# A change to a kernel

A Trainium2 kernel in raw Bass. Each change is traced through the code before it is run; then its result is given, and at the end why.

## The inputs

From the reference program:

~~~python
kernel_name = 'mk_xattn_ffn_d1_seqx_r8_0a059a'
~~~

The reference program's inputs, by name, type and shape:

~~~text
x: float32 [4, 256, 256]
ctx_1024: float32 [4, 256, 128]
L0_xattn_in_proj_w: float32 [256, 128]
L0_xattn_conv_w: float32 [256, 4]
L0_xattn_conv_b: float32 [256]
L0_xattn_x_proj_w: float32 [40, 256]
L0_xattn_dt_proj_w: float32 [256, 8]
L0_xattn_dt_proj_b: float32 [256]
L0_xattn_A_log: float32 [256, 16]
L0_xattn_D: float32 [256]
L0_ffn_Wg: float32 [256, 8]
L0_ffn_w1: float32 [8, 256, 1024]
L0_ffn_w2: float32 [8, 1024, 256]
~~~

## The kernel

This version passes the check below. Parts that the changes do not touch are left out, as marked.

~~~python
from contextlib import ExitStack
import numpy as np
import concourse.bass as bass
from concourse import mybir
F32 = mybir.dt.float32
F32R = mybir.dt.float32r
BF16 = mybir.dt.bfloat16
U32 = mybir.dt.uint32
ALU = mybir.AluOpType
ACT = mybir.ActivationFunctionType
AX = mybir.AxisListType
P = 128
B, L, DM = 4, 256, 256
DC = 128
DI, DS, TAPS, DR = 256, 16, 4, 8
EC = DI // P
T = B * L
TILES = T // P
HALVES = 2
HT = T // HALVES
HTILES = HT // P
HB = B // HALVES
NE, TOPK, DFF = 8, 2, 1024
CAP = (5 * T * TOPK // NE + 3) // 4
SLOTS = NE * CAP
ET = (CAP + P - 1) // P
EROWS = [min(P, CAP - t * P) for t in range(ET)]
FC = DFF // P
KC = DM // P
ROW = DM + 2
# ... lines 31 to 37 stand in the diff
BC = 2 * DS
# ... lines 39 to 47 stand in the diff
        def alloc(stack, name, shape, dt=F32):
            return stack.enter_context(nc.sbuf_tensor(name, shape, dt))
        def sb(name, shape, dt=F32):
            return alloc(ctx, name, shape, dt)
        cst = sb("cst", [P, NCONST])
        ident = cst[:, CID:CID + P]
        ch = sb("ch", [P, EC, NCH])
        x1 = sb("x1", [P, TILES, DM])
        wgs = sb("wgs", [P, KC, NE])
# ... lines 57 to 60 left out
        anegs = sb("anegs", [P, EC, DS])
# ... lines 62 to 64 left out
        onesf = sb("onesf", [P, P])
# ... lines 66 to 71 left out
        rz = sb("rz", [P, TILES])
        nmz = sb("nmz", [P, TILES])
        vx = sb("vx", [P, TILES])
        rx = sb("rx", [P, TILES])
        nmx = sb("nmx", [P, TILES])
# ... lines 77 to 84 left out
        cum = sb("cum", [P, HTILES, NE])
# ... lines 86 to 92 left out
        def sm(name, shape, dt=F32):
            return alloc(scan_mem, name, shape, dt)
        xnat = sm("xnat", [P, TILES, DM])
# ... lines 96 to 101 stand in the diff
        u = sm("u", [P, EC, T])
        delta = sm("delta", [P, EC, T])
        du = sm("du", [P, EC, T])
# ... lines 105 to 118 stand in the diff
        w2lo = sb("w2lo", [P, FC, DM], F32R)
        xe = sb("xe", [P, ET, ROW])
        xthi = sb("xthi", [P, KC, SLOTS], F32R)
# ... lines 122 to 125 left out
        eo = sb("eo", [P, ET, DM])
        resl = sb("resl", [P, TOPK, TILES, DM])
        ps = ctx.enter_context(nc.psum_tensor("ps", [P, 8, HT], F32))
# ... lines 129 to 141 stand in the diff
            "res_in0 res_in1 res_in2 res_in3 sum_done out_done dve_step").split()}
        block = ctx.enter_context(nc.Block())
        @block.sync
        def _(sp):
            sp.dma_start(inps[:], inproj_t).then_inc(s["inp_in"], 16)
            for hb in range(HALVES):
                sp.dma_start(ctxs[:, halves(hb)], ctx_t[:, halves(hb)]).then_inc(s[f"ctx_in{hb}"], 16)
            sp.dma_start(xnat[:], x).then_inc(s["x_in"], 16)
            sp.dma_start(cst[:], consts).then_inc(s["small_in"], 16)
# ... lines 151 to 187 left out
        def _(pool):
# ... lines 189 to 191 left out
            nc.gpsimd.memset(fill[:, 0:DM + 1], 0.0)
            nc.gpsimd.memset(fill[:, DM + 1:ROW], DROPPED).then_inc(s["fill_made"], 1)
            pool.sem_inc(s["dbu_done"], 2)
# ... lines 195 to 204 stand in the diff
                nc.gpsimd.tensor_tensor(dbu[par][:], du[:, :, halves(hb)],
                                        bsb[par][:, None, :].to_broadcast([P, EC, HT]), ALU.mult
                                        ).then_inc(s["dbu_done"], 1)
            def row_rstd(hb):
                tiles = slice(hb * HTILES, (hb + 1) * HTILES)
                pool.wait_ge(s["ln_var"], hb + 1)
# ... lines 211 to 233 stand in the diff
            send(0)
            row_rstd(1)
            send(1)
# ... lines 237 to 247 left out
            for e in range(NE):
                pool.wait_ge(s["w2_in"], 16 * (e + 1))
                for m in range(WP):
                    fs = slice(m * FP, (m + 1) * FP)
                    pool.wait_ge(s["w2hi_done"], WP * e + m + 1)
                    nc.gpsimd.tensor_tensor(w2lo[:, fs, :], w2raw[:, fs, :], w2hi[:, fs, :].bitcast(F32),
                                            ALU.subtract).then_inc(s["w2lo_done"], 1)
                if e >= 1:
                    send_results(e - 1)
# ... lines 257 to 294 stand in the diff
                    nc.scalar.activation(spr[hb][:, c, :], v, ACT.Relu, bias=ch[:, c, DTB:DTB + 1]
                                         ).then_inc(s["sp_relu"], 1)
# ... lines 297 to 307 stand in the diff
                nc.scalar.activation(bsb[par][:], ps[:, BBANK, :], ACT.Copy).then_inc(s["b_done"], 1)
            def decay(g, par):
# ... lines 310 to 367 stand in the diff
                act.wait_ge(s["h_psum"], FC * e)
                nc.scalar.activation(w1hi[:, :, cols], w1raw[:, :, cols], ACT.Copy
                                     ).then_inc(s["w1hi_done"], 1)
            def split_w2(e, m):
# ... lines 372 to 374 left out
                nc.scalar.activation(w2hi[:, fs, :], w2raw[:, fs, :], ACT.Copy).then_inc(s["w2hi_done"], 1)
# ... lines 376 to 382 left out
            def gated_rows(e):
                act.wait_ge(s["r_psum"], e + 1)
                act.wait_ge(s["res_out"], 16 * ET * e)
                for t in range(2):
                    nc.scalar.activation(eo[:, t, :], ps[:, 6, t * DM:(t + 1) * DM], ACT.Copy,
                                         scale=gates[:, bass.ds(e * ET + t, 1), 0]).then_inc(s["r_act"], 1)
            def expert(e, first, last):
# ... lines 390 to 400 left out
                nc.scalar.activation(eot[:], ps[:, 4:6, 0:CAP], ACT.Copy).then_inc(s["o_done"], 1)
# ... lines 402 to 407 left out
            expert(NE - 1, False, True)
            gated_rows(NE - 1)
# ... lines 410 to 437 stand in the diff
                for n in range(4):
                    j, c = 2 * m + n // 2, n % 2
                    ins = nc.tensor.transpose(
                        ps[:, m % 2, n * P:(n + 1) * P],
                        zs[:, (j // 2) * 2 + c, (j % 2) * P:(j % 2 + 1) * P], ident)
                ins.then_inc(s["zt_psum"], 1)
            def b_cast(hb, g, n):
                pe.wait_ge(s["b_done"], g)
                nc.tensor.matmul(ps[:, BBANK, :], sels[:, bass.ds(n * P, P)], stack[:, halves(hb)],
                                 start=True, stop=True).then_inc(s["b_psum"], 1)
            def c_cast(hb, g, n):
                pe.wait_ge(s["mult_done"], g + 2)
                nc.tensor.matmul(ps[:, CBANK, :], sels[:, bass.ds((DS + n) * P, P)], stack[:, halves(hb)],
                                 start=True, stop=True).then_inc(s["c_psum"], 1)
            def state_sum(g, par, last=False):
                pe.wait_ge(s["mult_done"], g + 3)
                for t in range(HTILES):
                    for c in range(EC):
# ... lines 456 to 479 stand in the diff
                    last = nc.tensor.matmul(before[:, t:HTILES, :], ones[:], mh[:, 0:HTILES - t, :],
                                            start=False, stop=False, skip_group_check=True)
                for j in range(hb * HTILES):
# ... lines 483 to 551 stand in the diff
            pe.wait_ge(s["lg_done"], 2)
            counts(1)
# ... lines 554 to 615 left out
        def _(dve):
            steps = [0]
            def link(ins):
# ... lines 619 to 624 stand in the diff
            link(ins)
            for j in range(TILES):
# ... lines 627 to 647 stand in the diff
            dve.wait_ge(s["wg_psum"], 1)
# ... lines 649 to 692 stand in the diff
                dve.wait_ge(s["dbu_done"], g + 3)
                nc.vector.tensor_tensor_scan(h[par][:].rearrange("p c t -> p (c t)"),
                                             da[par].rearrange("p c t -> p (c t)"),
                                             dbu[par][:].rearrange("p c t -> p (c t)"), 0.0,
                                             ALU.mult, ALU.add).then_inc(s["scan_done"], 1)
            def mult(g, par):
                dve.wait_ge(s["scan_done"], g + 3)
                dve.wait_ge(s["c_psum"], g + 1)
                dve.wait_ge(s["ysum_done"], g + 1)
                nc.vector.tensor_tensor(hc[par][:], h[par][:],
                                        ps[:, CBANK:CBANK + 1, :].to_broadcast([P, EC, HT]),
                                        ALU.mult).then_inc(s["mult_done"], 1)
            def steps_of(g0, lo, hi):
                with dve.Fori(lo, hi) as i:
                    scan(g0 + 2 * i + 1, 1)
# ... lines 708 to 721 stand in the diff
                for j in range(hb * HTILES, (hb + 1) * HTILES):
                    ins = nc.vector.bn_stats(stats[:, j, :], x1[:, j, :])
# ... lines 724 to 727 left out
                nc.vector.tensor_scalar(vx[:, tiles], mvx[:, tiles, 1], EPS, None, ALU.add
                                        ).then_inc(s["ln_var"], 1)
            def choose(hb):
                tiles = slice(hb * HTILES, (hb + 1) * HTILES)
# ... lines 732 to 755 left out
            def place(hb):
                tiles = slice(hb * HTILES, (hb + 1) * HTILES)
                dve.wait_ge(s["top_exp"], hb + 1)
                link(nc.vector.tensor_reduce(rsum[:, tiles], etop[:, tiles, :], AX.X, ALU.add))
                link(nc.vector.reciprocal(rsum[:, tiles], rsum[:, tiles]))
                nc.vector.tensor_tensor(xrow[:, tiles, :, DM], etop[:, tiles, 0:TOPK],
                                        rsum[:, tiles, None].to_broadcast([P, HTILES, TOPK]), ALU.mult
                                        ).then_inc(s["gates_done"], 1)
                dve.wait_ge(s["pos_done"], hb + 1)
                link(nc.vector.tensor_tensor(ohc[:, tiles, :, :], oh[:, tiles, :, :],
                                             cum[:, :, None, :].to_broadcast([P, HTILES, TOPK, NE]), ALU.mult))
                link(nc.vector.tensor_reduce(pos[:, tiles, :], ohc[:, tiles, :, :], AX.X, ALU.add))
                link(nc.vector.scalar_tensor_tensor(out=slot[:, tiles, :], in0=topf[:, tiles, :],
                                                    scalar=float(CAP), in1=pos[:, tiles, :],
                                                    op0=ALU.mult, op1=ALU.add))
                link(nc.vector.tensor_scalar(pos[:, tiles, :], pos[:, tiles, :], float(CAP), DROPPED,
                                             ALU.is_ge, ALU.mult))
# ... lines 773 to 794 stand in the diff
            def low_w1(e, m):
                cols = slice(m * FP * P, (m + 1) * FP * P)
                dve.wait_ge(s["w1hi_done"], WP * e + m + 1)
                nc.vector.tensor_tensor(w1lo[:, :, cols], w1raw[:, :, cols], w1hi[:, :, cols].bitcast(F32),
                                        ALU.subtract).then_inc(s["w1lo_done"], 1)
            def rows_lo(e):
                slots = bass.ds(e * CAP, CAP)
                dve.wait_ge(s["xe_in"], 32 * (e + 1))
                for t0, t1, rows in ((0, 2, P), (2, 3, EROWS[2])):
                    tiles = bass.ds(e * ET + t0, t1 - t0)
# ... lines 805 to 839 left out
            for q in range(4):
                tiles = slice(2 * q, 2 * q + 2)
# ... lines 842 to 845 left out
def kernel(x, ctx_1024, L0_xattn_in_proj_w, L0_xattn_conv_w, L0_xattn_conv_b, L0_xattn_x_proj_w,
# ... lines 847 to 850 left out
    from concourse.bass_utils import run_bass_kernel_spmd
    def by_chunk(a):
# ... lines 853 to 859 stand in the diff
    consts[:, CTRI:CTRI + P] = np.triu(np.ones((P, P)), 1)
    for j in range(TILES):
# ... lines 862 to 864 left out
    sel = np.zeros((3, BC, BC, P), ml_dtypes.bfloat16)
    for n in range(BC):
        sel[:, n, n, :] = 1.0
    arrays = {
        "x": by_chunk(np.asarray(x).reshape(T, DM)),
        "ctx_t": np.asarray(ctx_1024).reshape(T, DC).T,
# ... lines 871 to 876 stand in the diff
        "w2": np.asarray(L0_ffn_w2).reshape(NE, FC, P, DM).transpose(0, 2, 1, 3),
        "consts": consts,
# ... lines 879 to 881 left out
    ins, feed = {}, {}
    for name, a in arrays.items():
        a = np.ascontiguousarray(a)
        feed["in_" + name] = a
        ins[name] = nc.dram_tensor("in_" + name, a.shape, mybir.dt.from_np(a.dtype), kind="ExternalInput").ap()
    out = nc.dram_tensor("out", [T, DM], F32, kind="ExternalOutput").ap()
    build(nc, out=out, **ins)
    r = run_bass_kernel_spmd(nc, [feed], core_ids=[0])
    return r.results[0]["out"].reshape(B, L, DM)
~~~

## The check

Each version is built for the chip and then run in the instruction-level simulator with its race detector on. The run must end, and the outputs must be finite and agree with the reference within bounds. A version can fail by a data race, a semaphore race, a deadlock, NaN or inf, wrong values, a read of memory that it has not written, or a refusal by the build. The simulator fills memory that was never written with NaN and refuses most reads of bytes that still belong to an earlier tile.

## Change 1, to the kernel above

~~~diff
--- before.py
+++ after.py
@@ -31,7 +31,7 @@
 NROWS = T * TOPK
 DROPPED = 8192.0
 EPS = 1e-5
-CW, CB, DTB, DSK, ALOG, NCH = 0, TAPS, TAPS + 1, TAPS + 2, TAPS + 3, TAPS + 3 + DS
+CB, DTB, DSK, ALOG, NCH = 0, 1, 2, 3, 3 + DS
 CID, CTRI, CDST = 0, P, 2 * P
 CIOTA = CDST + TILES * TOPK
 NCONST = CIOTA + NE
@@ -39,9 +39,11 @@
 XPC = 3 * BC + DR
 WP = 4
 FP = FC // WP
+DTBANK = [2, 0]
+ROUTE, COUNT = 2, 7
 def halves(hb):
     return slice(hb * HT, (hb + 1) * HT)
-def build(nc, x, ctx_t, inproj_t, xproj_t, dtproj_t, chan, wg, w1, w2, consts, sel, out):
+def build(nc, x, ctx_t, inproj_t, xproj_t, dtproj_t, conv_w, chan, wg, w1, w2, consts, sel, out):
     xe_dram = nc.dram_tensor("expert_rows", [SLOTS, ROW], F32, kind="Internal").ap()
     res_dram = nc.dram_tensor("result_rows", [NROWS, DM], F32, kind="Internal").ap()
     with ExitStack() as ctx:
@@ -96,6 +98,8 @@
         zst = sm("zst", [P, TILES, DM])
         xrow = sm("xrow", [P, TILES, TOPK, ROW])
         inps = sm("inps", [P, DI])
+        cwb = sm("cwb", [P, TAPS, DI])
+        ctxs = sm("ctxs", [P, T])
         xps = sm("xps", [P, EC, XPC])
         dtps = sm("dtps", [3 * BC + DR, DI])
         dtlo = sm("dtlo", [3 * BC + DR, T])
@@ -105,14 +109,15 @@
         sels = sm("sels", [3 * BC, BC * P], BF16)
         stack = sm("stack", [3 * BC, T], BF16)
         rest = sm("rest", [3 * BC, HT])
+        zs = sm("zs", [P, TILES, DM])
         spr = [sm(f"spr{i}", [P, EC, HT]) for i in range(HALVES)]
+        spe1 = sm("spe1", [P, EC, HT])
+        spl1 = sm("spl1", [P, EC, HT])
         bsb = [sm(f"bsb{i}", [P, HT]) for i in range(2)]
         dbu = [sm(f"dbu{i}", [P, EC, HT]) for i in range(2)]
         h = [sm(f"h{i}", [P, EC, HT]) for i in range(2)]
         hc = [sm(f"hc{i}", [P, EC, HT]) for i in range(2)]
-        ctxs = du[:, 0, :]
-        zs = delta[:].rearrange("p e (j d) -> p (e j) d", d=DM)
-        conv, spe, spl = h, hc, dbu
+        spe, spl = [hc[0], spe1], [dbu[0], spl1]
         xnt = spr[0]
         scan_mem.close()
         w2hi = sb("w2hi", [P, FC, DM], F32R)
@@ -129,13 +134,14 @@
         y = ps[:, 0:2, :].rearrange("p b (t e) -> p (b t) e", e=DI)
         da = [ps[:, 2:4, :], ps[:, 4:6, :]]
         CBANK, BBANK = 6, 7
+        LBANK = [BBANK, 4]
         s = {n: ctx.enter_context(nc.semaphore(n)) for n in (
             "ctx_in0 ctx_in1 inp_in x_in small_in sel_in w1_in w2_in xe_in fill_made xe_filled res_filled "
             "z_stats z_rstd z_scale zs_done zt_psum zt_done wg_psum wg_done "
-            "xin_psum conv_first conv_done u_done xp_psum dtlo_done hi_done stack_done "
-            "dt_psum sp_abs sp_exp sp_relu sp_ln delta_done du_done a_exp a_done "
+            "cw_in ch_in cw_done conv_psum u_done xp_psum dtlo_done hi_done stack_done "
+            "dt_psum sp_abs sp_exp sp_relu sp_sum sp_ln delta_done du_done a_exp a_done "
             "b_psum b_done c_psum da_done scan_done dbu_done mult_done ysum_done "
-            "x1_done ln_var ln_rstd ln_scale xn_done xt_psum xt_done lg_psum lg_done top_sub top_exp "
+            "y_used x1_done ln_var ln_rstd ln_scale xn_done xt_psum xt_done lg_psum lg_done top_sub top_exp "
             "multi_done pos_psum pos_done gates_done slots_done scattered "
             "w1hi_done w1lo_done w2hi_done w2lo_done xet_psum xthi_done xtlo_done meta_done "
             "h_psum hthi_done htlo_done o_psum o_done r_psum r_act r_dve res_out "
@@ -195,10 +201,17 @@
             pool.wait_ge(s["z_stats"], 1)
             pool.wait_ge(s["fill_made"], 1)
             nc.gpsimd.tensor_tensor(rz[:], vz[:], nhalf[:], ALU.pow).then_inc(s["z_rstd"], 1)
-            for hb in range(HALVES):
-                pool.wait_ge(s["delta_done"], EC * (hb + 1))
-                nc.gpsimd.tensor_tensor(du[:, :, halves(hb)], delta[:, :, halves(hb)], u[:, :, halves(hb)],
-                                        ALU.mult).then_inc(s["du_done"], 1)
+            def max_plus_exp(hb):
+                for c in range(EC):
+                    pool.wait_ge(s["sp_relu"], hb * EC + c + 1)
+                    pool.wait_ge(s["sp_exp"], hb * EC + c + 1)
+                    nc.gpsimd.tensor_tensor(spr[hb][:, c, :], spr[hb][:, c, :], spe[hb][:, c, :], ALU.add
+                                            ).then_inc(s["sp_sum"], 1)
+            def delta_u(hb):
+                for c in range(EC):
+                    pool.wait_ge(s["delta_done"], EC * hb + c + 1)
+                    nc.gpsimd.tensor_tensor(du[:, c, halves(hb)], delta[:, c, halves(hb)],
+                                            u[:, c, halves(hb)], ALU.mult).then_inc(s["du_done"], 1)
             def step(hb, g, par):
                 pool.wait_ge(s["b_done"], g + 1)
                 pool.wait_ge(s["scan_done"], g + 1)
@@ -211,23 +224,33 @@
                 nc.gpsimd.tensor_tensor(rx[:, tiles], vx[:, tiles], nhalf[:, tiles], ALU.pow
                                         ).then_inc(s["ln_rstd"], 1)
             def send(hb):
-                pool.wait_ge(s["xn_done"], hb + 1)
                 pool.wait_ge(s["gates_done"], hb + 1)
                 pool.wait_ge(s["slots_done"], hb + 1)
                 for j in range(hb * HTILES, (hb + 1) * HTILES):
+                    pool.wait_ge(s["xn_done"], j + 1)
                     for k in range(TOPK):
                         nc.gpsimd.indirect_dma_start(
                             xe_dram, bass.IndirectOffsetOnAxis(ap=sloti[:, j, k:k + 1], axis=0),
                             xrow[:, j, k, :], None, bounds_check=SLOTS - 1, oob_is_err=False
                         ).then_inc(s["scattered"], 16)
-            pool.wait_ge(s["du_done"], HALVES)
-            with pool.Fori(0, DS // 2) as i:
+            max_plus_exp(0)
+            delta_u(0)
+            pool.wait_ge(s["du_done"], EC)
+            step(0, 0, 0)
+            step(0, 1, 1)
+            max_plus_exp(1)
+            with pool.Fori(1, 3) as i:
                 for par in range(2):
                     step(0, 2 * i + par, par)
-            step(1, DS, 0)
-            step(1, DS + 1, 1)
+            delta_u(1)
+            with pool.Fori(3, DS // 2) as i:
+                for par in range(2):
+                    step(0, 2 * i + par, par)
+            pool.wait_ge(s["du_done"], EC * HALVES)
+            for n in range(4):
+                step(1, DS + n, n % 2)
             row_rstd(0)
-            with pool.Fori(1, DS // 2) as i:
+            with pool.Fori(2, DS // 2) as i:
                 for par in range(2):
                     step(1, DS + 2 * i + par, par)
             pool.wait_ge(s["xe_filled"], 16)
@@ -257,38 +280,29 @@
             send_results(NE - 1)
         @block.scalar
         def _(act):
-            act.dma_start(ch[:], chan).then_inc(s["small_in"], 16)
+            act.dma_start(cwb[:], conv_w[None, :, :].to_broadcast([P, TAPS, DI])).then_inc(s["cw_in"], 16)
+            act.dma_start(ch[:], chan).then_inc(s["ch_in"], 16)
             act.dma_start(xps[:], xproj_t).then_inc(s["small_in"], 16)
-            act.wait_ge(s["small_in"], 80)
-            for hb in range(HALVES):
-                for c in range(EC):
-                    act.wait_ge(s["xin_psum"], hb * EC + c + 1)
-                    nc.scalar.activation(conv[hb][:, c, :], ps[:, 2 + hb * EC + c, :], ACT.Identity,
-                                         bias=ch[:, c, CB:CB + 1], scale=ch[:, c, CW + TAPS - 1:CW + TAPS]
-                                         ).then_inc(s["conv_first"], 1)
-            for hb in range(HALVES):
-                for c in range(EC):
-                    act.wait_ge(s["conv_done"], hb * EC + c + 1)
-                    nc.scalar.activation(u[:, c, halves(hb)], conv[hb][:, c, :], ACT.Silu
-                                         ).then_inc(s["u_done"], 1)
+            def conv_silu(hb):
+                for c in range(EC):
+                    act.wait_ge(s["conv_psum"], hb * EC + c + 1)
+                    nc.scalar.activation(u[:, c, halves(hb)], ps[:, 2 + hb * EC + c, :], ACT.Silu,
+                                         bias=ch[:, c, CB:CB + 1]).then_inc(s["u_done"], 1)
             def parts(hb):
                 act.wait_ge(s["xp_psum"], hb + 1)
-                nc.scalar.activation(dtlo[3 * BC:3 * BC + DR, halves(hb)], ps[3 * BC:3 * BC + DR, 6 + hb, :],
+                nc.scalar.activation(dtlo[3 * BC:3 * BC + DR, halves(hb)], ps[3 * BC:3 * BC + DR, 6, :],
                                      ACT.Copy).then_inc(s["dtlo_done"], 1)
-                nc.scalar.activation(stack[:, halves(hb)], ps[0:3 * BC, 6 + hb, :], ACT.Copy
+                nc.scalar.activation(stack[:, halves(hb)], ps[0:3 * BC, 6, :], ACT.Copy
                                      ).then_inc(s["hi_done"], 1)
-            parts(0)
-            act.wait_ge(s["z_scale"], 1)
-            for j in range(TILES):
-                ins = nc.scalar.activation(zs[:, j, :], xnat[:, j, :], ACT.Silu,
-                                           bias=nmz[:, j:j + 1], scale=rz[:, j:j + 1])
-            ins.then_inc(s["zs_done"], 1)
-            parts(1)
-            nc.scalar.activation(anegs[:], ch[:, :, ALOG:ALOG + DS], ACT.Exp).then_inc(s["a_exp"], 1)
-            for hb in range(HALVES):
+            def z_silu(tiles):
+                for j in tiles:
+                    ins = nc.scalar.activation(zs[:, j, :], xnat[:, j, :], ACT.Silu,
+                                               bias=nmz[:, j:j + 1], scale=rz[:, j:j + 1])
+                ins.then_inc(s["zs_done"], 1)
+            def softplus(hb):
                 for c in range(EC):
                     q = hb * EC + c
-                    v = ps[:, 2 + q, :]
+                    v = ps[:, DTBANK[hb] + c, :]
                     act.wait_ge(s["dt_psum"], q + 1)
                     nc.scalar.activation(spe[hb][:, c, :], v, ACT.Abs, bias=ch[:, c, DTB:DTB + 1]
                                          ).then_inc(s["sp_abs"], 1)
@@ -297,11 +311,19 @@
                     act.wait_ge(s["sp_abs"], q + 1)
                     nc.scalar.activation(spe[hb][:, c, :], spe[hb][:, c, :], ACT.Exp, scale=-1.0
                                          ).then_inc(s["sp_exp"], 1)
-            for hb in range(HALVES):
                 for c in range(EC):
                     act.wait_ge(s["sp_exp"], hb * EC + c + 1)
                     nc.scalar.activation(spl[hb][:, c, :], spe[hb][:, c, :], ACT.Ln, bias=1.0
                                          ).then_inc(s["sp_ln"], 1)
+            act.wait_ge(s["ch_in"], 16)
+            conv_silu(0)
+            act.wait_ge(s["z_scale"], 1)
+            z_silu(range(0, 4))
+            parts(0)
+            z_silu(range(4, 8))
+            nc.scalar.activation(anegs[:], ch[:, :, ALOG:ALOG + DS], ACT.Exp).then_inc(s["a_exp"], 1)
+            softplus(0)
+            conv_silu(1)
             def b_copy(g, par):
                 act.wait_ge(s["b_psum"], g + 1)
                 act.wait_ge(s["dbu_done"], g + 1)
@@ -310,58 +332,69 @@
                 hb, n = g // DS, g % DS
                 act.wait_ge(s["scan_done"], g + 1)
                 for c in range(EC):
+                    if g == 0:
+                        act.wait_ge(s["delta_done"], c + 1)
                     nc.scalar.activation(
                         da[par][:, c, :].rearrange("p (b l) -> p b l", b=HB)[:, :, 1:L],
                         delta[:, c, halves(hb)].rearrange("p (b l) -> p b l", b=HB)[:, :, 1:L],
                         ACT.Exp, scale=anegs[:, c, n:n + 1]).then_inc(s["da_done"], 1)
-            def x1_turned(hb, c):
-                act.wait_ge(s["xt_psum"], KC * hb + c + 1)
-                nc.scalar.activation(xnt[:, c, :], ps[:, BBANK - (hb * (1 - c)), :], ACT.Copy
-                                     ).then_inc(s["xt_done"], 1)
+            def x1_turned(hb, m):
+                act.wait_ge(s["xt_psum"], 2 * hb + m + 1)
+                nc.scalar.activation(xnt[:, :, m * 2 * P:(m + 1) * 2 * P],
+                                     ps[:, BBANK - hb * (1 - m), :].rearrange("p (c t) -> p c t", c=KC),
+                                     ACT.Copy).then_inc(s["xt_done"], 1)
             def logits_out(hb):
                 act.wait_ge(s["lg_psum"], hb + 1)
                 nc.scalar.activation(lg[:, hb * HTILES:(hb + 1) * HTILES, :],
-                                     ps[:, BBANK, 0:HTILES * NE].rearrange("p (t e) -> p t e", e=NE),
+                                     ps[:, LBANK[hb], 0:HTILES * NE].rearrange("p (t e) -> p t e", e=NE),
                                      ACT.Copy).then_inc(s["lg_done"], 1)
             def counts_out(hb):
                 act.wait_ge(s["pos_psum"], hb + 1)
-                nc.scalar.activation(cum[:], ps[:, BBANK, 0:HTILES * NE].rearrange("p (t e) -> p t e", e=NE),
+                nc.scalar.activation(cum[:], ps[:, LBANK[hb], 0:HTILES * NE].rearrange("p (t e) -> p t e", e=NE),
                                      ACT.Copy).then_inc(s["pos_done"], 1)
-            def normalise(hb):
-                act.wait_ge(s["ln_scale"], hb + 1)
-                for j in range(hb * HTILES, (hb + 1) * HTILES):
-                    ins = nc.scalar.activation(xrow[:, j, :, 0:DM],
-                                               x1[:, j:j + 1, :].to_broadcast([P, TOPK, DM]), ACT.Identity,
-                                               bias=nmx[:, j:j + 1], scale=rx[:, j:j + 1])
-                ins.then_inc(s["xn_done"], 1)
+            def normalise(j):
+                act.wait_ge(s["ln_scale"], j // HTILES + 1)
+                nc.scalar.activation(xrow[:, j, :, 0:DM],
+                                     x1[:, j:j + 1, :].to_broadcast([P, TOPK, DM]), ACT.Identity,
+                                     bias=nmx[:, j:j + 1], scale=rx[:, j:j + 1]).then_inc(s["xn_done"], 1)
             def top_exp(hb):
                 act.wait_ge(s["top_sub"], hb + 1)
                 tiles = slice(hb * HTILES, (hb + 1) * HTILES)
                 nc.scalar.activation(etop[:, tiles, :], etop[:, tiles, :], ACT.Exp).then_inc(s["top_exp"], 1)
-            act.wait_ge(s["delta_done"], EC * HALVES)
-            act.wait_ge(s["a_done"], 1)
-            b_copy(0, 0)
+            act.wait_ge(s["a_done"], 2)
             for g in range(HALVES * DS):
+                if g == 0:
+                    b_copy(0, 0)
+                if g == DS:
+                    act.wait_ge(s["delta_done"], EC * HALVES)
                 decay(g, g % 2)
-                if g == DS + 3:
-                    x1_turned(0, 1)
-                    logits_out(0)
+                if g == 1:
+                    parts(1)
                 if g + 1 < HALVES * DS:
                     b_copy(g + 1, 1 - g % 2)
-                if g == DS + 2:
+                if g == 1:
+                    softplus(1)
+                if g == DS + ROUTE:
                     x1_turned(0, 0)
-                if g == DS + 5:
-                    normalise(0)
-                if g == DS + 8:
+                if g == DS + ROUTE + 1:
+                    x1_turned(0, 1)
+                if g == DS + ROUTE + 2:
+                    logits_out(0)
+                if DS + ROUTE + 3 <= g < DS + ROUTE + 3 + HTILES:
+                    normalise(g - (DS + ROUTE + 3))
+                if g == DS + ROUTE + 4:
                     top_exp(0)
-                if g == DS + 10:
+                if g == DS + COUNT:
                     counts_out(0)
             x1_turned(1, 0)
             x1_turned(1, 1)
+            normalise(HTILES)
+            normalise(HTILES + 1)
             logits_out(1)
-            normalise(1)
             top_exp(1)
             counts_out(1)
+            normalise(HTILES + 2)
+            normalise(HTILES + 3)
             def split_w1(e, m):
                 cols = slice(m * FP * P, (m + 1) * FP * P)
                 act.wait_ge(s["w1_in"], 16 * (e + 1))
@@ -410,28 +443,25 @@
         @block.tensor
         def _(pe):
             pe.sem_inc(s["ysum_done"], 2)
-            pe.wait_ge(s["inp_in"], 16)
-            for hb in range(HALVES):
-                pe.wait_ge(s[f"ctx_in{hb}"], 16)
-                for c in range(EC):
-                    nc.tensor.matmul(ps[:, 2 + hb * EC + c, :], inps[:, c * P:(c + 1) * P],
-                                     ctxs[:, halves(hb)], start=True, stop=True).then_inc(s["xin_psum"], 1)
-            pe.wait_ge(s["small_in"], 80)
-            pe.wait_ge(s["fill_made"], 1)
-            for c in range(KC):
-                ins = nc.tensor.matmul(ps[:, 0, 0:NE], onesf[:], wgs[:, c, :], start=(c == 0),
-                                       stop=(c == KC - 1))
-            ins.then_inc(s["wg_psum"], 1)
-            for hb in range(HALVES):
+            def conv(hb):
+                for c in range(EC):
+                    acc = ps[:, 2 + hb * EC + c, :].rearrange("p (b l) -> p b l", b=HB)
+                    src = ctxs[:, halves(hb)].rearrange("p (b l) -> p b l", b=HB)
+                    for k in range(TAPS):
+                        ins = nc.tensor.matmul(acc[:, :, k:L], cwb[:, TAPS - 1 - k, c * P:(c + 1) * P],
+                                               src[:, :, 0:L - k], start=(k == 0), stop=(k == TAPS - 1),
+                                               skip_group_check=True)
+                    ins.then_inc(s["conv_psum"], 1)
+            def x_proj(hb):
                 pe.wait_ge(s["u_done"], EC * (hb + 1))
                 for c in range(EC):
-                    ins = nc.tensor.matmul(ps[0:XPC, 6 + hb, :], xps[:, c, :], u[:, c, halves(hb)],
+                    ins = nc.tensor.matmul(ps[0:XPC, 6, :], xps[:, c, :], u[:, c, halves(hb)],
                                            start=(c == 0), stop=(c == EC - 1))
                 ins.then_inc(s["xp_psum"], 1)
-            for hb in range(HALVES):
+            def dt_proj(hb):
                 pe.wait_ge(s["dtlo_done"], hb + 1)
                 for c in range(EC):
-                    nc.tensor.matmul(ps[:, 2 + hb * EC + c, :], dtps[3 * BC:3 * BC + DR, c * P:(c + 1) * P],
+                    nc.tensor.matmul(ps[:, DTBANK[hb] + c, :], dtps[3 * BC:3 * BC + DR, c * P:(c + 1) * P],
                                      dtlo[3 * BC:3 * BC + DR, halves(hb)], start=True, stop=True
                                      ).then_inc(s["dt_psum"], 1)
             def z_turn(m):
@@ -456,24 +486,26 @@
                         ins = nc.tensor.matmul(y[:, t, c * P:(c + 1) * P], hc[par][:, c, t * P:(t + 1) * P],
                                                ident, start=False, stop=last, skip_group_check=True)
                 ins.then_inc(s["ysum_done"], 1)
-            def turn_x1(hb, c):
-                for t in range(HTILES):
-                    pe.wait_ge(s["x1_done"], 2 * hb + t // 2 + 1)
-                    ins = nc.tensor.transpose(ps[:, BBANK - (hb * (1 - c)), t * P:(t + 1) * P],
-                                              x1[:, hb * HTILES + t, c * P:(c + 1) * P], ident)
+            def turn_x1(hb, m):
+                pe.wait_ge(s["x1_done"], 2 * hb + m + 1)
+                for c in range(KC):
+                    for t in range(2):
+                        ins = nc.tensor.transpose(
+                            ps[:, BBANK - hb * (1 - m), (2 * c + t) * P:(2 * c + t + 1) * P],
+                            x1[:, hb * HTILES + 2 * m + t, c * P:(c + 1) * P], ident)
                 ins.then_inc(s["xt_psum"], 1)
             def logits(hb):
                 pe.wait_ge(s["wg_done"], 1)
-                pe.wait_ge(s["xt_done"], KC * (hb + 1))
                 for t in range(HTILES):
+                    pe.wait_ge(s["xt_done"], 2 * hb + t // 2 + 1)
                     for c in range(KC):
-                        ins = nc.tensor.matmul(ps[:, BBANK, t * NE:(t + 1) * NE], xnt[:, c, t * P:(t + 1) * P],
+                        ins = nc.tensor.matmul(ps[:, LBANK[hb], t * NE:(t + 1) * NE], xnt[:, c, t * P:(t + 1) * P],
                                                wgs[:, c, :], start=(t == 0 and c == 0), stop=(c == KC - 1),
                                                skip_group_check=True)
                 ins.then_inc(s["lg_psum"], 1)
             def counts(hb):
                 pe.wait_ge(s["multi_done"], hb + 1)
-                before = ps[:, BBANK, 0:HTILES * NE].rearrange("p (t e) -> p t e", e=NE)
+                before = ps[:, LBANK[hb], 0:HTILES * NE].rearrange("p (t e) -> p t e", e=NE)
                 mh = multi[:, hb * HTILES:(hb + 1) * HTILES, :]
                 last = nc.tensor.matmul(before, tri[:], mh, start=True, stop=False, skip_group_check=True)
                 for t in range(1, HTILES):
@@ -483,69 +515,88 @@
                     last = nc.tensor.matmul(before, ones[:], multi[:, j:j + 1, :].to_broadcast([P, HTILES, NE]),
                                             start=False, stop=False, skip_group_check=True)
                 last.then_inc(s["pos_psum"], 1)
+            pe.wait_ge(s["ctx_in0"], 16)
+            pe.wait_ge(s["cw_done"], 1)
+            conv(0)
+            pe.wait_ge(s["small_in"], 64)
+            pe.wait_ge(s["fill_made"], 1)
+            for c in range(KC):
+                ins = nc.tensor.matmul(ps[:, 0, 0:NE], onesf[:], wgs[:, c, :], start=(c == 0),
+                                       stop=(c == KC - 1))
+            ins.then_inc(s["wg_psum"], 1)
+            x_proj(0)
+            dt_proj(0)
+            pe.wait_ge(s["ctx_in1"], 16)
+            conv(1)
             pe.wait_ge(s["sel_in"], 16)
+            pe.wait_ge(s["stack_done"], 1)
+            b_cast(0, 0, 0)
+            pe.wait_ge(s["wg_done"], 1)
+            for m in range(4):
+                pe.wait_ge(s["zs_done"], m // 2 + 1)
+                if m >= 2:
+                    pe.wait_ge(s["zt_done"], m - 1)
+                z_turn(m)
+            x_proj(1)
+            b_cast(0, 1, 1)
+            pe.wait_ge(s["zt_done"], 4)
+            dt_proj(1)
+            b_cast(0, 2, 2)
             pe.wait_ge(s["stack_done"], 2)
-            b_cast(0, 0, 0)
-            pe.wait_ge(s["zs_done"], 1)
-            pe.wait_ge(s["wg_done"], 1)
-            z_turn(0)
-            z_turn(1)
-            for m in (2, 3):
-                pe.wait_ge(s["zt_done"], m - 1)
-                z_turn(m)
-            b_cast(0, 1, 1)
-            def turn_steps(hb, g0, lo, hi):
-                with pe.Fori(lo, hi) as i:
-                    for par in range(2):
-                        g = g0 + 2 * i + par
-                        b_cast(hb, g + 2, 2 * i + par + 2)
-                        c_cast(hb, g, 2 * i + par)
-                        state_sum(g - 1, 1 - par)
-            for hb in range(HALVES):
-                g0 = hb * DS
-                pe.wait_ge(s["a_done"], 2)
-                if hb == 0:
-                    pe.wait_ge(s["zt_done"], 4)
-                else:
-                    pe.wait_ge(s["x1_done"], 2)
+            def open_sums(hb):
                 for t in range(HTILES):
                     for c in range(EC):
                         nc.tensor.matmul(y[:, t, c * P:(c + 1) * P],
                                          u[:, c, hb * HT + t * P:hb * HT + (t + 1) * P], diagd[:, c, :],
                                          start=(t % 2 == 0 and c == 0), stop=False, skip_group_check=True)
-                for n in range(2):
-                    b_cast(hb, g0 + n + 2, n + 2)
-                    c_cast(hb, g0 + n, n)
-                    if n:
-                        state_sum(g0 + n - 1, 1 - n)
-                if hb == 0:
-                    turn_steps(hb, g0, 1, DS // 2 - 1)
-                else:
-                    for c in range(KC):
-                        pe.wait_ge(s["b_done"], g0 + 4)
-                        if c:
-                            pe.wait_ge(s["xt_done"], 1)
-                        turn_x1(0, c)
-                        if c == 0:
-                            c_cast(1, g0 + 2, 2)
-                            state_sum(g0 + 1, 1)
+            def turn_steps(hb, lo, hi):
+                with pe.Fori(lo, hi) as i:
+                    for par in range(2):
+                        g = hb * DS + 2 * i + par
+                        b_cast(hb, g + 2, 2 * i + par + 2)
+                        c_cast(hb, g, 2 * i + par)
+                        state_sum(g - 1, 1 - par)
+            c_cast(0, 0, 0)
+            pe.wait_ge(s["sp_relu"], EC * HALVES)
+            pe.wait_ge(s["a_done"], 2)
+            open_sums(0)
+            b_cast(0, 3, 3)
+            c_cast(0, 1, 1)
+            state_sum(0, 0)
+            turn_steps(0, 1, DS // 2 - 1)
+            for n in (DS - 2, DS - 1):
+                b_cast(1, n + 2, n + 2 - DS)
+                c_cast(0, n, n)
+                state_sum(n - 1, 1 - n % 2)
+            c_cast(1, DS, 0)
+            state_sum(DS - 1, 1, last=True)
+            b_cast(1, DS + 2, 2)
+            c_cast(1, DS + 1, 1)
+            pe.wait_ge(s["y_used"], 1)
+            open_sums(1)
+            state_sum(DS, 0)
+            b_cast(1, DS + 3, 3)
+            for n in range(2, COUNT + 1):
+                g = DS + n
+                c_cast(1, g, n)
+                state_sum(g - 1, (n + 1) % 2)
+                if n in (ROUTE, ROUTE + 1, ROUTE + 2, COUNT):
+                    pe.wait_ge(s["b_done"], g + 2)
+                if n in (ROUTE, ROUTE + 1):
+                    turn_x1(0, n - ROUTE)
+                    pe.wait_ge(s["xt_done"], n - ROUTE + 1)
+                if n == ROUTE + 2:
                     logits(0)
                     pe.wait_ge(s["lg_done"], 1)
-                    b_cast(1, g0 + 4, 4)
-                    b_cast(1, g0 + 5, 5)
-                    c_cast(1, g0 + 3, 3)
-                    state_sum(g0 + 2, 0)
-                    turn_steps(hb, g0, 2, 5)
-                    pe.wait_ge(s["b_done"], g0 + 12)
+                if n == COUNT:
                     counts(0)
                     pe.wait_ge(s["pos_done"], 1)
-                    turn_steps(hb, g0, 5, DS // 2 - 1)
-                for n in (DS - 2, DS - 1):
-                    if hb + 1 < HALVES:
-                        b_cast(hb + 1, g0 + n + 2, n + 2 - DS)
-                    c_cast(hb, g0 + n, n)
-                    state_sum(g0 + n - 1, 1 - n % 2)
-                state_sum(g0 + DS - 1, 1, last=True)
+                b_cast(1, g + 2, n + 2)
+            turn_steps(1, (COUNT + 1) // 2, DS // 2 - 1)
+            for n in (DS - 2, DS - 1):
+                c_cast(1, DS + n, n)
+                state_sum(DS + n - 1, 1 - n % 2)
+            state_sum(2 * DS - 1, 1, last=True)
             turn_x1(1, 0)
             turn_x1(1, 1)
             logits(1)
@@ -619,6 +670,10 @@
                 steps[0] += 1
                 ins.then_inc(s["dve_step"], 1)
                 dve.wait_ge(s["dve_step"], steps[0])
+            dve.wait_ge(s["inp_in"], 16)
+            dve.wait_ge(s["cw_in"], 16)
+            nc.vector.tensor_tensor(cwb[:], cwb[:], inps[:, None, :].to_broadcast([P, TAPS, DI]), ALU.mult
+                                    ).then_inc(s["cw_done"], 1)
             dve.wait_ge(s["x_in"], 16)
             for j in range(TILES):
                 ins = nc.vector.bn_stats(stats[:, j, :], xnat[:, j, :])
@@ -627,21 +682,6 @@
                 ins = nc.vector.bn_aggr(mvz[:, j, :], stats[:, j, :])
             link(ins)
             nc.vector.tensor_scalar(vz[:], mvz[:, :, 1], EPS, None, ALU.add).then_inc(s["z_stats"], 1)
-            dve.wait_ge(s["small_in"], 80)
-            for hb in range(HALVES):
-                for c in range(EC):
-                    q = hb * EC + c
-                    acc = conv[hb][:, c, :].rearrange("p (b l) -> p b l", b=HB)
-                    src = ps[:, 2 + q, :].rearrange("p (b l) -> p b l", b=HB)
-                    dve.wait_ge(s["conv_first"], q + 1)
-                    for k in range(1, TAPS):
-                        ins = nc.vector.scalar_tensor_tensor(
-                            out=acc[:, :, k:L], in0=src[:, :, 0:L - k],
-                            scalar=ch[:, c, CW + TAPS - 1 - k:CW + TAPS - k],
-                            in1=acc[:, :, k:L], op0=ALU.mult, op1=ALU.add)
-                        if k < TAPS - 1:
-                            link(ins)
-                    ins.then_inc(s["conv_done"], 1)
             dve.wait_ge(s["z_rstd"], 1)
             nc.vector.scalar_tensor_tensor(out=nmz[:], in0=mvz[:, :, 0], scalar=-1.0, in1=rz[:],
                                            op0=ALU.mult, op1=ALU.mult).then_inc(s["z_scale"], 1)
@@ -649,44 +689,57 @@
             nc.vector.scalar_tensor_tensor(
                 out=wgs[:], in0=ps[:, 0:1, 0:NE].to_broadcast([P, KC, NE]), scalar=-1.0 / DM, in1=wgs[:],
                 op0=ALU.mult, op1=ALU.add).then_inc(s["wg_done"], 1)
-            for hb in range(HALVES):
+            def parts(hb):
                 cols = halves(hb)
                 dve.wait_ge(s["hi_done"], hb + 1)
-                dve.wait_ge(s["stack_done"], hb)
-                link(nc.vector.tensor_tensor(rest[:], ps[0:3 * BC, 6 + hb, :], stack[:, cols], ALU.subtract))
+                link(nc.vector.tensor_tensor(rest[:], ps[0:3 * BC, 6, :], stack[:, cols], ALU.subtract))
                 nc.vector.tensor_copy(stack[BC:2 * BC, cols], rest[BC:2 * BC, :])
                 link(nc.vector.tensor_copy(stack[2 * BC:3 * BC, cols], rest[2 * BC:3 * BC, :]))
-                link(nc.vector.tensor_tensor(rest[2 * BC:3 * BC, :], rest[2 * BC:3 * BC, :],
-                                             stack[2 * BC:3 * BC, cols], ALU.subtract))
-                nc.vector.tensor_copy(stack[2 * BC:3 * BC, cols], rest[2 * BC:3 * BC, :]
-                                      ).then_inc(s["stack_done"], 1)
-            dve.wait_ge(s["a_exp"], 1)
-            nc.vector.tensor_scalar(anegs[:], anegs[:], -1.0, None, ALU.mult).then_inc(s["a_done"], 1)
+                nc.vector.tensor_tensor(stack[2 * BC:3 * BC, cols], rest[2 * BC:3 * BC, :],
+                                        stack[2 * BC:3 * BC, cols], ALU.subtract
+                                        ).then_inc(s["stack_done"], 1)
+            def softplus(hb):
+                for c in range(EC):
+                    dve.wait_ge(s["sp_exp"], hb * EC + c + 1)
+                    ins = nc.vector.tensor_scalar(delta[:, c, halves(hb)], spe[hb][:, c, :], 1.0, -1.0,
+                                                  ALU.add, ALU.add)
+                link(ins)
+                for c in range(EC):
+                    d = delta[:, c, halves(hb)]
+                    dve.wait_ge(s["sp_sum"], hb * EC + c + 1)
+                    ins = nc.vector.tensor_tensor(d, spr[hb][:, c, :], d, ALU.subtract)
+                link(ins)
+                for c in range(EC):
+                    d = delta[:, c, halves(hb)]
+                    dve.wait_ge(s["sp_ln"], hb * EC + c + 1)
+                    nc.vector.tensor_tensor(d, spl[hb][:, c, :], d, ALU.add).then_inc(s["delta_done"], 1)
+            def z_turned(m):
+                dve.wait_ge(s["zt_psum"], m + 1)
+                nc.vector.tensor_copy(zst[:, 2 * m:2 * m + 2, :], ps[:, m % 2, :]
+                                      .rearrange("p (j d) -> p j d", j=2)).then_inc(s["zt_done"], 1)
+            parts(0)
+            dve.wait_ge(s["ch_in"], 16)
+            dve.wait_ge(s["small_in"], 64)
             for c in range(EC):
                 ins = nc.vector.tensor_scalar(diagd[:, c, :], ident, ch[:, c, DSK:DSK + 1], None, ALU.mult)
             ins.then_inc(s["a_done"], 1)
-            for m in range(4):
-                dve.wait_ge(s["zt_psum"], m + 1)
-                nc.vector.tensor_copy(zst[:, 2 * m:2 * m + 2, :], ps[:, m % 2, :]
-                                      .rearrange("p (j d) -> p j d", j=2)).then_inc(s["zt_done"], 1)
-            for hb in range(HALVES):
-                for c in range(EC):
-                    q = hb * EC + c
-                    d = delta[:, c, halves(hb)]
-                    dve.wait_ge(s["sp_exp"], q + 1)
-                    link(nc.vector.tensor_scalar(d, spe[hb][:, c, :], 1.0, -1.0, ALU.add, ALU.add))
-                    link(nc.vector.tensor_tensor(d, spe[hb][:, c, :], d, ALU.subtract))
-                    dve.wait_ge(s["sp_relu"], q + 1)
-                    link(nc.vector.tensor_tensor(d, spr[hb][:, c, :], d, ALU.add))
-                    dve.wait_ge(s["sp_ln"], q + 1)
-                    nc.vector.tensor_tensor(d, spl[hb][:, c, :], d, ALU.add).then_inc(s["delta_done"], 1)
-            for sl in range(2):
-                nc.vector.memset(da[sl].rearrange("p c (b l) -> p (c b) l", l=L)[:, :, 0:1], 0.0
-                                 ).then_inc(s["scan_done"], 1)
-            dve.sem_inc(s["mult_done"], 2)
             nc.vector.tensor_copy(tri[:], cst[:, CTRI:CTRI + P])
             for j in range(TILES):
                 nc.vector.tensor_copy(xrow[:, j, :, DM + 1], cst[:, CDST + TOPK * j:CDST + TOPK * (j + 1)])
+            dve.wait_ge(s["a_exp"], 1)
+            nc.vector.tensor_scalar(anegs[:], anegs[:], -1.0, None, ALU.mult).then_inc(s["a_done"], 1)
+            for sl in range(2):
+                if sl == 0:
+                    dve.wait_ge(s["sp_relu"], EC)
+                else:
+                    dve.wait_ge(s["u_done"], EC * HALVES)
+                nc.vector.memset(da[sl].rearrange("p c (b l) -> p (c b) l", l=L)[:, :, 0:1], 0.0
+                                 ).then_inc(s["scan_done"], 1)
+                if sl == 0:
+                    softplus(0)
+            dve.sem_inc(s["mult_done"], 2)
+            for m in range(4):
+                z_turned(m)
             def scan(g, par):
                 dve.wait_ge(s["mult_done"], g + 1)
                 dve.wait_ge(s["da_done"], EC * (g + 1))
@@ -708,14 +761,14 @@
                     mult(g0 + 2 * i, 0)
                     scan(g0 + 2 * i + 2, 0)
                     mult(g0 + 2 * i + 1, 1)
-            def residual(hb):
-                dve.wait_ge(s["ysum_done"], (hb + 1) * DS + 2)
-                for m in range(2):
-                    tiles = slice(hb * HTILES + 2 * m, hb * HTILES + 2 * m + 2)
-                    link(nc.vector.tensor_tensor(x1[:, tiles, :], y[:, 2 * m:2 * m + 2, :], zst[:, tiles, :],
-                                                 ALU.mult))
-                    nc.vector.tensor_tensor(x1[:, tiles, :], x1[:, tiles, :], xnat[:, tiles, :], ALU.add
-                                            ).then_inc(s["x1_done"], 1)
+            def gate_y(hb, m):
+                tiles = slice(hb * HTILES + 2 * m, hb * HTILES + 2 * m + 2)
+                return nc.vector.tensor_tensor(x1[:, tiles, :], y[:, 2 * m:2 * m + 2, :], zst[:, tiles, :],
+                                               ALU.mult)
+            def add_x(hb, m):
+                tiles = slice(hb * HTILES + 2 * m, hb * HTILES + 2 * m + 2)
+                nc.vector.tensor_tensor(x1[:, tiles, :], x1[:, tiles, :], xnat[:, tiles, :], ALU.add
+                                        ).then_inc(s["x1_done"], 1)
             def variance(hb):
                 tiles = slice(hb * HTILES, (hb + 1) * HTILES)
                 dve.wait_ge(s["x1_done"], 2 * hb + 2)
@@ -773,22 +826,41 @@
                 nc.vector.tensor_tensor(sloti[:, tiles, :], slot[:, tiles, :], pos[:, tiles, :], ALU.add
                                         ).then_inc(s["slots_done"], 1)
             scan(0, 0)
-            steps_of(0, 0, DS // 2 - 1)
+            parts(1)
+            steps_of(0, 0, 1)
+            softplus(1)
+            steps_of(0, 1, DS // 2 - 1)
             scan(DS - 1, 1)
             mult(DS - 2, 0)
             scan(DS, 0)
             mult(DS - 1, 1)
-            residual(0)
+            scan(DS + 1, 1)
+            mult(DS, 0)
+            dve.wait_ge(s["ysum_done"], DS + 2)
+            gate_y(0, 0)
+            gate_y(0, 1).then_inc(s["y_used"], 1)
+            dve.wait_ge(s["y_used"], 1)
+            add_x(0, 0)
+            add_x(0, 1)
+            scan(DS + 2, 0)
+            mult(DS + 1, 1)
             variance(0)
-            steps_of(DS, 0, 2)
-            choose(0)
-            steps_of(DS, 2, 6)
-            place(0)
-            steps_of(DS, 6, DS // 2 - 1)
+            for n in range(2, COUNT + 1):
+                scan(DS + n + 1, (n + 1) % 2)
+                mult(DS + n, n % 2)
+                if n == ROUTE + 2:
+                    choose(0)
+                if n == COUNT:
+                    place(0)
+            steps_of(DS, (COUNT + 1) // 2, DS // 2 - 1)
             scan(2 * DS - 1, 1)
             mult(2 * DS - 2, 0)
             mult(2 * DS - 1, 1)
-            residual(1)
+            dve.wait_ge(s["ysum_done"], HALVES * DS + 2)
+            gate_y(1, 0)
+            link(gate_y(1, 1))
+            add_x(1, 0)
+            add_x(1, 1)
             variance(1)
             choose(1)
             place(1)
@@ -853,7 +925,7 @@
         a = np.asarray(a)
         return a.reshape(a.shape[0] // P, P, -1).transpose(1, 0, 2)
     x_proj = np.asarray(L0_xattn_x_proj_w).T
-    chan = np.concatenate([np.asarray(L0_xattn_conv_w)] + [np.asarray(a).reshape(DI, -1) for a in (
+    chan = np.concatenate([np.asarray(a).reshape(DI, -1) for a in (
         L0_xattn_conv_b, L0_xattn_dt_proj_b, L0_xattn_D, L0_xattn_A_log)], axis=1)
     consts = np.zeros((P, NCONST), np.float32)
     consts[:, CID:CID + P] = np.eye(P)
@@ -871,6 +943,7 @@
         "inproj_t": np.asarray(L0_xattn_in_proj_w).T,
         "xproj_t": by_chunk(np.concatenate([x_proj[:, DR:]] * 3 + [x_proj[:, 0:DR]], axis=1)),
         "dtproj_t": np.asarray(L0_xattn_dt_proj_w).T,
+        "conv_w": np.asarray(L0_xattn_conv_w).reshape(DI, TAPS).T,
         "chan": by_chunk(chan),
         "wg": by_chunk(L0_ffn_Wg),
         "w1": np.asarray(L0_ffn_w1).reshape(NE, KC, P, DFF).transpose(0, 2, 1, 3),
~~~

### Trace

1. Hunks in order.
- Constants: `CW` goes, `NCH` becomes 19, and `DTBANK`, `ROUTE`, `COUNT`, `conv_w` arrive.
- Buffers: `cwb`, `ctxs`, `zs`, `spe1`, `spl1` are separate now; `spe[0]` is `hc[0]` and `spl[0]` is `dbu[0]`. `LBANK = [7, 4]`.
- Semaphores: `cw_in`, `ch_in`, `cw_done`, `conv_psum`, `sp_sum`, `y_used` added; `xin_psum`, `conv_first`, `conv_done` removed.
- Pool: `max_plus_exp`, `delta_u`, step loops split, `send` waits per tile.
- ACT: SiLU straight from PSUM, `softplus(hb)`, new interleave.
- PE: convolution by matmul, both projections in bank 6, second dt in banks 0 and 1, new tail order.
- DVE: weight product, softplus, gate split, new step order.
- Host: `conv_w` is fed transposed.

2. Does the folded convolution compute the same thing? `cwb` holds tap times `inps`; tap `TAPS-1-k` multiplies `src[:, :, 0:L-k]` into `acc[:, :, k:L]`. With k=0 all 512 columns start; k=1..3 add 2×255, 2×254, 2×253 columns within each batch row. Per the Trainium skill's PSUM page, the starting matmul sets the bits and later ones add. DVE waits `inp_in` and `cw_in`; PE waits `cw_done` and `ctx_in`. Values agree.

3. Is `small_in` 64 complete? `ch` moved to `ch_in`, removing 16 from 80. ACT waits `ch_in` before the bias; DVE waits both before `diagd`. PE waits 64 before `wgs`, and DVE follows through `wg_psum`.

4. Space: new buffers are 4096+4096+8192+4096+4096 = 24576 B. The printed scan buffers sum to 138176 B, and the visible base is mostly `x1` at 8192. The total including left-out buffers cannot be formed, but the printed part sits far below the skill's 208 KiB.

5. Early banks. conv(0) uses 2,3; `x_proj(0)` waits `u_done` 2, so dt(0) reuses them after SiLU read them. conv(1) uses 4,5. Bank 6 is rewritten by `x_proj(1)` after PE waited `dtlo_done` 1 and `stack_done` 1, covering both readers. dt(1) in 0,1 waits `zt_done` 4. `open_sums(0)` waits `sp_relu` 4, the last ACT read of those banks. `c_cast(0,0,0)` waits `stack_done` 2 before bank 6. The memset of `da[0]` waits `sp_relu` 2, that of `da[1]` `u_done` 4. Each bank changes owner behind a wait.

6. Aliases in softplus. ACT fills `hc[0]` and `dbu[0]`; Pool adds into `spr`. DVE waits `sp_exp`, `sp_sum`, `sp_ln`, so `mult(0)` overwrites `hc[0]` after all readers. Pool overwrites `dbu[0]` in step 0 after `delta_done` 2. The formula is relu + e − ((1+e)−1) + ln(1+e), as before; dependent DVE operations have `link` between them. `parts(0)` loses its own `stack_done` wait, but `parts(1)` comes after the links of softplus(0), which wait for later DVE instructions. The new third part reads and writes the same `stack` region exactly, with both SBUF inputs at partition 64.

7. Startup deadlock? ACT at g=0 needs `b_psum` 2, from PE after `z_turn(3)` and `x_proj(1)`. These need `zt_done` 2 and `u_done` 4, both reached without that copy. At g=1, `parts(1)` feeds dt(1), then `b_cast(0,2,2)`; `b_copy(2)` needs `dbu_done` 3 from step 0. DVE scan(0) needs `da_done` 2 and `dbu_done` 3, then `parts(1)` gives `stack_done` 2. PE opens sums after `softplus(1)` on ACT. DVE scan(2) needs decay(2), which follows that softplus, and Pool step 2, which follows `max_plus_exp(1)`. Pool steps 2..5 need scans only through 3, and DVE runs softplus(1) on Pool's earlier sums. No cycle.

8. Half boundary. `c_cast(1,16,0)` needs `mult_done` 18 = 2+16. `state_sum(15)` raises `ysum_done` to 18. DVE runs scan(17), mult(16), then gates y. PE's `c_cast(1,17,1)` needs 19, met by mult(16), before PE waits `y_used`. `open_sums(1)` therefore overwrites banks 0,1 after both gates read them. DVE waits `y_used` before adding x. The cycle question closes.

9. Routing steps. At n=2, g=18, PE needs `mult_done` 20 (mult 17) and `b_done` 20 (copy 19), then turns x1 into bank 7. ACT reads it at g=18 after copy 19, and `b_cast` 20 follows `xt_done` 1. At n=4 `b_done` is 22 and logits needs `xt_done` 2; DVE's scan(21) waits decay(21), behind logits, whose requirement is mult(19), already issued. At n=7 `b_done` 25 precedes counts; `multi_done` came from choose at n=4, and scan(24) waits on this completed chain. `turn_steps(1,4,7)` casts 26..31, so each B is cast once. Tile columns `(2*c+t)*P` match the ACT rearrangement.

10. Tail. Turns use banks 6 then 7, matching ACT. `state_sum(31)` waits `mult_done` 34, so scan(31) has finished with bank 4 and, transitively, copy 31 with bank 7. logits(1) uses bank 4, counts(1) waits `lg_done` 2, and ACT reads `LBANK[1]`. The expert phase needs rows whose slots depend on `pos_done`.

11. Could `normalise(HTILES)` before `logits_out(1)` hang? It needs `ln_scale` 2. Pool's `row_rstd(1)` follows `send(0)`, whose xn, gates and slots waits are satisfied from half 0. The line incrementing `ln_scale` is left out, probably in `choose`; if it stood after the `lg_done` wait there, this order would hang. Nothing printed shows that position, so it stays a residual risk.

12. Memory reuse. `xthi` now covers `xrow`, `cwb`, `ctxs`; its writers follow the expert rows, which follow the scatters and PE's early reads. `w2hi` over `xnat` is written by ACT after `top_sub` 2, later than DVE's `add_x(1)`. `w2lo` over `zst` is written by Pool after `slots_done` 2.

13. Weighing: no printed fault remains. The riskiest new access is `open_sums(1)` overwriting y; `pe.wait_ge(s["y_used"], 1)` orders it. The unseen `ln_scale` position is the main doubt. The forecast is a pass.

Verdict before the run: it passes the check (chance of passing: 81 in 100).

### Result

The version passed the check.

## Why change 1 passed

A near version deadlocked:

~~~text
DeadlockException: Deadlock detected!
simulate(): machine quiescent with 44 timeline(s) still parked — deadlock:
  core 0 I-1208: parked on SemWait { wait: SyncWait { sync_type: semaphore, id: 145, ant_name: Some("mult_done"), wait_mode: sem_ge_imm, wait_value: Some(20), wait_reg: None }, receive_overhead_ns: 29 }
  core 0 I-2140: parked on SemWait { wait: SyncWait { sync_type: semaphore, id: 144, ant_name: Some("dbu_done"), wait_mode: sem_ge_imm, wait_value: Some(21), wait_reg: None }, receive_overhead_ns: 7 }
[cut]
~~~

From that version to this one:

~~~diff
--- before.py
+++ after.py
@@ -248,8 +248,8 @@
                     step(0, 2 * i + par, par)
             pool.wait_ge(s["du_done"], EC * HALVES)
-            step(1, DS, 0)
-            step(1, DS + 1, 1)
+            for n in range(4):
+                step(1, DS + n, n % 2)
             row_rstd(0)
-            with pool.Fori(1, DS // 2) as i:
+            with pool.Fori(2, DS // 2) as i:
                 for par in range(2):
                     step(1, DS + 2 * i + par, par)
~~~

The easiest place to break is Pool's `row_rstd(0)`, which waits `ln_var` 1. DVE raises that in `variance(0)`, now issued after `scan(DS + 2, 0)`.

`dbu_done` starts at 2 and step g raises it to g+3. `scan(18)` waits for 21, so Pool must finish step 18 before it blocks on `ln_var`. The line `for n in range(4):` issues steps 16 to 19 first. Step 19 needs `scan_done` 20, given by scan(17), and `b_done` 20. Copy 19 for that needs from Pool only `dbu_done` 20, given by step 17; `decay(18)` ahead of it on ACT needs `scan_done` 19, given by scan(16), and its broadcast stands before the routing loop. The later loop starts at `pool.Fori(2, DS // 2)`, so no step repeats.

The near version issued only steps 16 and 17 before `row_rstd(0)`. Pool then waited for a variance behind scan(18), and scan(18) waited for step 18 behind Pool. I-2140, parked on `dbu_done` 21, is likely scan(18). I-1208, parked on `mult_done` 20, is likely PE's `c_cast(1, 18, 2)`, which needs mult(17), issued behind that scan. The rule is from the code: a step that a scan needs must not stand behind a wait fed after that scan.

On a chip. No chip run of this version is shown, and a pass in the simulator leaves that open.

The trace in hindsight. The forecast was right, but its reasons miss the place where the near version broke. Step 8 says "The cycle question closes" after walking PE and DVE only. It never sets Pool's `row_rstd(0)` against `variance(0)` behind scan(18) and `dbu_done` 21. Step 7 stops at Pool steps 2 to 5, and step 11 takes up only `row_rstd(1)`.

Step 6 puts the lost wait in the wrong half with "`parts(0)` loses its own `stack_done` wait": that wait was for 0 and did nothing. The wait that mattered was for 1, in the second half. Its "as before" for the softplus formula holds in algebra only: the old code formed e − ((1+e)−1) first and then added relu, while the new code rounds relu + e on Pool before the subtraction. The pass shows that the values stayed within the bounds.

Step 11's open place of the `ln_scale` increment and step 9's use of `multi_done` rest on left-out lines. The pass shows that neither hung in the simulated run. It also settles the space total left open in step 4.

To carry over. When a reorder puts a statistic behind a later scan on one engine, check that the engine waiting for that statistic has already issued every step that scan needs, with the counts written out.
